# A change to a kernel

A Trainium2 kernel in Tile for eight cores. Each change is traced through the code before it is run; then its result is given, and at the end why.

## The inputs

From the reference program:

~~~python
kernel_name = 'mk_vit_tower_postln_d1_tok_img1024_r4_ba3360'
~~~

The reference program's inputs, by name, type and shape, before any split over the cores:

~~~text
x: bfloat16 [32, 3, 96, 96]
L0_tok_W: bfloat16 [256, 768]
L0_tok_b: bfloat16 [256]
L0_attn_bv_q: bfloat16 [16, 16]
L0_attn_bv_k: bfloat16 [16, 16]
L0_attn_bv_v: bfloat16 [16, 16]
L0_ffn_gate_w: bfloat16 [8, 256]
L0_ffn_gate_b: bfloat16 [8]
L0_ffn_w1: bfloat16 [8, 256, 352]
L0_ffn_b1: bfloat16 [8, 352]
L0_ffn_w3: bfloat16 [8, 256, 352]
L0_ffn_b3: bfloat16 [8, 352]
L0_ffn_w2: bfloat16 [8, 352, 256]
L0_ffn_b2: bfloat16 [8, 256]
L0_ffn_sw1: bfloat16 [256, 352]
L0_ffn_sb1: bfloat16 [352]
L0_ffn_sw3: bfloat16 [256, 352]
L0_ffn_sb3: bfloat16 [352]
L0_ffn_sw2: bfloat16 [352, 256]
L0_ffn_sb2: bfloat16 [256]
~~~

## The kernel

This version passes the check below.

~~~python
import numpy as np
import ml_dtypes
import concourse.bass as bass
import concourse.tile as tile
from concourse import mybir
from concourse.libnrt import (
    PhysicalAddress,
    get_dma_mask_from_physical,
    logical_to_physical_core_id,
)
F32 = mybir.dt.float32
BF = mybir.dt.bfloat16
ACT = mybir.ActivationFunctionType
OP = mybir.AluOpType
AX = mybir.AxisListType
NT = 144
NE, H, D = 8, 352, 256
NG = 9
EPS = 1e-5
def input_shard_spec():
    return {"x": (("core_a", "core_b", "hbm"), None, None, None)}
def _consts():
    c = np.zeros((128, 166), np.float32)
    c[:, :128] = np.eye(128)
    k = np.arange(128) % 64
    q = np.arange(36)
    c[:, 128:164] = (k[:, None] <= q[None, :]) & (k[:, None] < 36)
    par = (np.arange(128) // 16) % 2
    c[:, 164] = par == 0
    c[:, 165] = par == 1
    return c.astype(ml_dtypes.bfloat16)
def kernel(tc, ins, outs):
    nc = tc.nc
    ET = mybir.EngineType
    whole = lambda t: t[tuple(slice(None) for _ in t.shape)]
    ins = {k: whole(t) for k, t in ins.items()}
    out = whole(outs[0])
    with (
        tc.sbuf_pool(name="sb", bufs=1) as sb,
        tc.psum_pool(name="ps", bufs=1) as ps,
        tc.manual_schedule(engines={ET.PE, ET.Activation, ET.DVE, ET.Pool, ET.SP}),
    ):
        body(tc, nc, ins, out, sb, ps)
def body(tc, nc, ins, out, sb, ps):
    x = ins["x"]
    PE, V, S, G, SP = nc.tensor, nc.vector, nc.scalar, nc.gpsimd, nc.sync
    cst_d = nc.inline_tensor(_consts(), name="cst_table")
    cst = sb.tile([128, 166], BF, name="cst")
    wn = sb.tile([128, 2, 768], BF, name="wn")
    er = sb.tile([3, 256], BF, name="er")
    svr = sb.tile([128, 256], BF, name="svr")
    xs = sb.tile([72, 1536], BF, name="xs")
    SP.dma_start(out=xs[:], in_=x.rearrange("b c (h p) w -> (b c h) (p w)", p=16))
    S.dma_start(out=wn[:], in_=ins["L0_tok_W"].rearrange("(k p) d -> p k d", p=128))
    G.dma_start(out=cst[:], in_=cst_d[:, :])
    dum = sb.tile([128, 1], F32, name="dum")
    V.memset(dum[:], 0.0)
    S.activation(dum[:], dum[:], ACT.Silu)
    S.dma_start(out=er[0:1, :], in_=ins["L0_tok_b"].unsqueeze(0))
    S.dma_start(out=er[1:2, :], in_=ins["L0_attn_bv_q"].rearrange("h d -> (h d)").unsqueeze(0))
    S.dma_start(out=er[2:3, :], in_=ins["L0_attn_bv_k"].rearrange("h d -> (h d)").unsqueeze(0))
    S.dma_start(out=svr[:], in_=ins["L0_attn_bv_v"].rearrange("h d -> (h d)").partition_broadcast(128))
    sw1 = sb.tile([128, 2, H], BF, name="sw1")
    sw3 = sb.tile([128, 2, H], BF, name="sw3")
    sw2 = sb.tile([128, 3, D], BF, name="sw2")
    w1a = sb.tile([128, 2, NE, H], BF, name="w1a")
    w3a = sb.tile([128, 2, NE, H], BF, name="w3a")
    w2a = sb.tile([128, NE, 3, D], BF, name="w2a")
    SP.dma_start(out=sw1[:], in_=ins["L0_ffn_sw1"].rearrange("(k p) h -> p k h", p=128))
    SP.dma_start(out=sw3[:], in_=ins["L0_ffn_sw3"].rearrange("(k p) h -> p k h", p=128))
    for i in range(4):
        e0, e1 = 2 * i, 2 * i + 2
        for k in range(2):
            for t, nm in ((w1a, "L0_ffn_w1"), (w3a, "L0_ffn_w3")):
                SP.dma_start(out=t[:, k, e0:e1, :],
                             in_=ins[nm][e0:e1, k * 128:(k + 1) * 128, :].rearrange("e p h -> p e h"))
        if i == 0:
            SP.dma_start(out=sw2[:, 0:2, :], in_=ins["L0_ffn_sw2"][0:256, :].rearrange("(c p) d -> p c d", p=128))
            SP.dma_start(out=sw2[0:96, 2, :], in_=ins["L0_ffn_sw2"][256:352, :])
        for e in range(e0, e1):
            SP.dma_start(out=w2a[:, e, 0:2, :], in_=ins["L0_ffn_w2"][e, 0:256, :].rearrange("(c p) d -> p c d", p=128))
        SP.dma_start(out=w2a[0:96, e0:e1, 2, :], in_=ins["L0_ffn_w2"][e0:e1, 256:352, :].rearrange("e p d -> p e d"))
    gw = sb.tile([8, 256], BF, name="gw")
    br = sb.tile([9, 2, H], BF, name="br")
    gbr = sb.tile([128, 8], BF, name="gbr")
    b2r = sb.tile([9, 256], BF, name="b2r")
    wz = sb.tile([128, 512], BF, name="wz")
    V.memset(wz[:], 0.0)
    pT = sb.tile([128, 2, 3, 4, 64], BF, name="pT")
    V.memset(pT[:], 0.0)
    ones = sb.tile([1, 128], BF, name="ones")
    V.memset(ones[:], 1.0)
    kT = sb.tile([128, 2, 4, 64], F32, name="kT")
    V.memset(kT[:, :, :, 36:64], 0.0)
    ident = cst[:, 0:128]
    parm = cst[:, 164:166]
    identf = sb.tile([128, 128], F32, name="identf")
    V.tensor_copy(identf[:], ident)
    maskf = sb.tile([128, 36], F32, name="maskf")
    V.tensor_copy(maskf[:], cst[:, 128:164])
    G.dma_start(out=gw[:], in_=ins["L0_ffn_gate_w"][:, :])
    G.dma_start(out=br[0:8, 0, :], in_=ins["L0_ffn_b1"][:, :])
    G.dma_start(out=br[0:8, 1, :], in_=ins["L0_ffn_b3"][:, :])
    G.dma_start(out=br[8:9, 0, :], in_=ins["L0_ffn_sb1"].unsqueeze(0))
    G.dma_start(out=br[8:9, 1, :], in_=ins["L0_ffn_sb3"].unsqueeze(0))
    G.dma_start(out=gbr[:], in_=ins["L0_ffn_gate_b"].partition_broadcast(128))
    G.dma_start(out=b2r[0:8, :], in_=ins["L0_ffn_b2"][:, :])
    G.dma_start(out=b2r[8:9, :], in_=ins["L0_ffn_sb2"].unsqueeze(0))
    epst = sb.tile([128, 1], F32, name="epst")
    G.memset(epst[:], EPS)
    nhalf = sb.tile([128, 1], F32, name="nhalf")
    G.memset(nhalf[:], -0.5)
    every = [sb.tile([72, 8, 256], BF, name=f"every{p}") for p in range(2)]
    for p in range(2):
        G.memset(every[p][:], 0.0)
    xfT = sb.tile([128, 2, 2, 128], F32, name="xfT")
    rw = sb.tile([128, 2, 9], BF, name="rw")
    G.memset(rw[:], 1.0)
    zt = [sb.tile([128, 3, NT], BF, name=f"zt{i}") for i in range(NG)]
    for i in range(NG):
        G.memset(zt[i][96:128, 2, :], 0.0)
    def spin(n, tag):
        warm = ps.tile([128, 512], F32, name="warm", tag=tag, bufs=4 if tag == "A" else 1)
        for i in range(n):
            PE.matmul(warm[:], wz[:, 0:128], wz[:], start=True, stop=True)
    spin(9, "R1")
    xr = sb.tile([72, 2, 6, 128], BF, name="xr")
    for hf in range(2):
        V.tensor_copy(xr[:, hf].rearrange("r w (p q) -> r p w q", p=8),
                      xs[:].rearrange("r (f p w q) -> r f p w q", f=2, p=8, w=6)[:, hf])
    for hf in range(2):
        pps = ps.tile([128, 6, 4, 3, 6], BF, name="pps", tag="A", bufs=4)
        for w in range(6):
            PE.transpose(pps[:, w].rearrange("p b c h -> p (b c h)"), xr[:, hf, w, :], ident[0:72, 0:72])
        for c in range(3):
            cp = V.tensor_copy if hf == 0 else S.copy
            cp(pT[:, hf, c, :, 0:36].rearrange("p b (h w) -> p b h w", w=6),
               pps[:, :, :, c, :].rearrange("p w b h -> p b h w"))
    wT = sb.tile([128, 2, 3, 256], BF, name="wT")
    for hf, cs in ((0, (0, 1, 2)), (1, (0, 1)), (1, (2,))):
        n = len(cs)
        wps = ps.tile([128, n, 256], BF, name="wps", tag="A" if n > 1 else "B1", bufs=4 if n > 1 else 1)
        for c in cs:
            for e in range(2):
                PE.transpose(wps[:, c - cs[0], e * 128:(e + 1) * 128],
                             wn[:, e, c * 256 + hf * 128:c * 256 + hf * 128 + 128], ident)
        cp = S.copy if n == 2 else V.tensor_copy
        cp(wT[:, hf, cs[0]:cs[0] + n], wps[:])
    spin(1, "R0")
    cps = ps.tile([128, 2, 3], F32, name="cps", tag="B0")
    for c in range(2):
        PE.matmul(cps[:, c, :], er[:, c * 128:(c + 1) * 128], ident[0:3, 0:3], start=True, stop=True)
    spin(1, "R0")
    ec = sb.tile([128, 2, 3], F32, name="ec")
    V.tensor_copy(ec[:], cps[:])
    tokb = lambda c: ec[:, c, 0:1]
    sg = sb.tile([128, 2, 2], F32, name="sg")
    S.activation(sg[:], ec[:, :, 1:3], ACT.Sign)
    msk = sb.tile([128, 2, 2], F32, name="msk")
    for c in range(2):
        V.tensor_scalar(msk[:, c, :], parm, sg[:, c, 0:1], sg[:, c, 1:2], OP.mult, OP.mult)
    qT = sb.tile([128, 2, 2, NT], F32, name="qT")
    pieces = [(hf, c) for hf in range(2) for c in range(3)]
    hpss = [ps.tile([128, NT], F32, name="hps", tag=f"B{e}") for e in range(2)]
    for hf in range(2):
        for e in range(2):
            for c in range(3):
                PE.matmul(hpss[e][:].rearrange("p (b t) -> p b t", b=4), wT[:, hf, c, e * 128:(e + 1) * 128],
                          pT[:, hf, c, :, 0:36], start=(hf == 0 and c == 0), stop=(hf == 1 and c == 2))
    for e in (1, 0):
        h4 = hpss[e][:].rearrange("p (b t) -> p b t", b=4)
        if e == 0:
            S.activation(kT[:, e, :, 0:36], h4, ACT.Identity, bias=tokb(e))
        else:
            V.tensor_scalar(kT[:, e, :, 0:36], h4, tokb(e), None, OP.add)
    q4 = lambda e, par: qT[:, e, par, :].rearrange("p (b t) -> p b t", b=4)
    S.activation(q4(1, 0), kT[:, 1, :, 0:36], ACT.Copy, scale=msk[:, 1, 0:1])
    for e, par in ((0, 0), (0, 1), (1, 1)):
        V.tensor_scalar(q4(e, par), kT[:, e, :, 0:36], msk[:, e, par:par + 1], None, OP.mult)
    svh = sb.tile([128, 256], F32, name="svh")
    S.activation(svh[:], svr[:], ACT.Sign)
    R = []
    vt = sb.tile([128, 2, 256], F32, name="vt")
    def rows(p):
        r = ps.tile([128, 256], F32, name=f"R{p}", tag=f"R{p}")
        R.append(r)
        PE.matmul(r[:], ones[:], er[0:1, :], start=True, stop=False)
        for n, (hf, c) in enumerate(pieces):
            PE.matmul(r[:], pT[:, hf, c, 2 * p:2 * p + 2, :].rearrange("p b t -> p (b t)"), wT[:, hf, c, :],
                      start=False, stop=(n == 5))
        V.scalar_tensor_tensor(vt[:, p, :], r[:], 0.5, svh[:], OP.mult, OP.mult)
    rows(0)
    at = []
    for j in range(4):
        s_ = ps.tile([128, 2, 2, 2, 36], F32, name=f"S{j}", tag="A", bufs=4)
        for s in range(2):
            for p in range(2):
                for c in range(2):
                    i = 2 * p + s
                    PE.matmul(s_[64 * s:64 * s + 64, p, c, :, :], kT[32 * j:32 * j + 32, c, i, :],
                              qT[32 * j:32 * j + 32, c, :, 36 * i:36 * i + 36],
                              start=True, stop=True, tile_position=(32 * j, 64 * s), skip_group_check=True)
        a = sb.tile([128, 8, 36], F32, name=f"at{j}")
        S.activation(a[:], s_[:].rearrange("p a b c q -> p (a b c) q"), ACT.Tanh, scale=0.5)
        V.scalar_tensor_tensor(a[:], a[:], 1.0, maskf[:].unsqueeze(1).broadcast_to((128, 8, 36)), OP.add, OP.mult)
        at.append(a[:].rearrange("p (a b c) q -> p a b c q", a=2, b=2))
    rows(1)
    bps = ps.tile([128, 70], F32, name="bps", tag="B0")
    def tail_columns():
        for m in range(2):
            for c in range(3):
                n = 128 if c < 2 else 96
                PE.matmul(bps[0:n, (m * 3 + c) * 9:(m * 3 + c) * 9 + 9], br[:, m, c * 128:c * 128 + n], ident[0:9, 0:9], start=True, stop=True)
        for c in range(2):
            PE.matmul(bps[:, 54 + c * 8:62 + c * 8], gw[:, c * 128:(c + 1) * 128], ident[0:8, 0:8], start=True, stop=True)
    cb = sb.tile([128, 2, 3, 9], F32, name="cb")
    gwT = sb.tile([128, 2, 8], F32, name="gwT")
    G.memset(cb[:], 0.0)
    stat = sb.tile([128, 2, 6], F32, name="stat")
    mv = sb.tile([128, 2, 2], F32, name="mv")
    rs1 = sb.tile([128, 2], F32, name="rs1")
    xf = sb.tile([128, 2, 256], F32, name="xf")
    nmr = sb.tile([128, 1], F32, name="nmr")
    for p in range(2):
        for j in range(4):
            for c in range(2):
                for par in range(2):
                    hd = c * 8 + j * 2 + par
                    for s in range(2):
                        PE.matmul(R[p][64 * s:64 * s + 36, hd * 16:hd * 16 + 16],
                                  at[j][64 * s:64 * s + 64, p, c, par, :],
                                  vt[64 * s:64 * s + 64, p, hd * 16:hd * 16 + 16],
                                  start=False, stop=True, tile_position=(64 * s, 64 * s), skip_group_check=True)
        if p == 0:
            tail_columns()
        else:
            spin(5, "B1")
        V.bn_stats(stat[:, p, :], R[p][:])
        V.bn_aggr(mv[:, p, :], stat[:, p, :])
        V.tensor_scalar(mv[:, p, 1:2], mv[:, p, 1:2], EPS, None, OP.add)
        G.tensor_tensor(rs1[:, p:p + 1], mv[:, p, 1:2], nhalf[:], OP.pow)
        if p == 0:
            V.tensor_copy(gwT[:], bps[:, 54:70].rearrange("p (c e) -> p c e", c=2))
            V.tensor_scalar(nmr[:], mv[:, 0, 0:1], rs1[:, 0:1], -1.0, OP.mult, OP.mult)
            S.copy(cb[:, :, 0:2, :], bps[:, 0:54].rearrange("p (m c e) -> p m c e", m=2, c=3)[:, :, 0:2, :])
            S.copy(cb[0:96, :, 2, :], bps[0:96, 0:54].rearrange("p (m c e) -> p m c e", m=2, c=3)[:, :, 2, :])
            S.activation(xf[:, 0, :], R[0][:], ACT.Identity, bias=nmr[:], scale=rs1[:, 0:1])
    V.tensor_scalar(xf[:, 1, :], R[1][:], mv[:, 1, 0:1], rs1[:, 1:2], OP.subtract, OP.mult)
    xT = sb.tile([128, 2, NT], BF, name="xT")
    lg = ps.tile([128, 2, 8], F32, name="lg", tag="R0")
    def logits(p):
        for c in range(2):
            PE.matmul(lg[:, p, :], xfT[:, c, p, :], gwT[:, c, :], start=(c == 0), stop=(c == 1))
    tps = [ps.tile([128, 2, 128], F32, name="tp", tag=f"B{1 - p}") for p in range(2)]
    xTv = xT[:].rearrange("p c (a s t) -> p c a s t", a=2, t=36)
    for p in range(2):
        for c in range(2):
            PE.transpose(tps[p][:, c, :], xf[:, p, c * 128:(c + 1) * 128], identf[:])
        tv = tps[p][:].rearrange("p c (s t) -> p c s t", t=64)[:, :, :, 0:36]
        if p == 0:
            S.copy(xfT[:, :, 0, :], tps[0][:])
            S.copy(xTv[:, :, 0], xfT[:, :, 0, :].rearrange("p c (s t) -> p c s t", t=64)[:, :, :, 0:36])
        else:
            V.tensor_copy(xTv[:, :, 1], tv)
            S.copy(xfT[:, :, 1, :], tps[1][:])
    with tc.collective(replica_groups=[list(range(8))], shared_outs=[every[0][:], every[1][:]], sems=2) as cc:
        order = [8] + list(range(8))
        def mats(e):
            if e == 8:
                return sw1, sw3
            return w1a[:, :, e, :], w3a[:, :, e, :]
        h1 = [sb.tile([128, NT], F32, name=f"h1_{i}") for i in range(9)]
        sts = [sb.tile([128, 3, NT], BF, name=f"st{i}") for i in range(NG)]
        hts = [sb.tile([128, 3, NT], BF, name=f"ht{i}") for i in range(NG)]
        hp = {}
        def up_pe(g, which=(0, 1)):
            a1, a3 = mats(order[g])
            if g not in hp:
                tags = (("B1", 1), ("R0", 1)) if g % 3 == 2 else (("A", 4), ("A", 4))
                hp[g] = [ps.tile([128, 3, NT], F32, name=f"hp{m}", tag=t, bufs=n) for m, (t, n) in zip((1, 3), tags)]
            for z in which:
                t, a = hp[g][z], (a1, a3)[z]
                for c in range(3):
                    n = 128 if c < 2 else 96
                    for k in range(2):
                        PE.matmul(t[0:n, c, :], a[:, k, c * 128:c * 128 + n], xT[:, k, :], start=(k == 0), stop=(k == 1))
        def up_h1(g, chunks=(0, 1, 2)):
            for c in chunks:
                n = 128 if c < 2 else 96
                S.activation(h1[(3 * g + c) % 9][0:n, :], hp[g][0][0:n, c, :], ACT.Identity,
                             bias=cb[0:n, 0, c, order[g]:order[g] + 1])
        def up_z(g, chunks=(0, 1, 2)):
            for c in chunks:
                n = 128 if c < 2 else 96
                V.scalar_tensor_tensor(zt[g][0:n, c, :], hp[g][1][0:n, c, :], cb[0:n, 1, c, order[g]:order[g] + 1],
                                       h1[(3 * g + c) % 9][0:n, :], OP.add, OP.mult)
        def up_elem(g):
            up_h1(g)
            up_z(g)
        def up_silu(g, q=slice(0, 3)):
            S.activation(sts[g][:, q, :], zt[g][:, q, :], ACT.Silu)
        def gate(g, pieces=(slice(0, 3),), silu=True):
            for q in pieces:
                n = q.stop - q.start
                if silu:
                    up_silu(g, q)
                if g > 0:
                    (G if g in (2, 4, 6) else V).tensor_tensor(hts[g][:, q, :], sts[g][:, q, :],
                                    Rb[:, order[g], :].unsqueeze(1).broadcast_to((128, n, NT)), OP.mult)
        Y = ps.tile([128, 2, NT], F32, name="Y", tag="R1")
        def down(g):
            e = order[g]
            h = sts[g] if g == 0 else hts[g]
            for c in range(3):
                n = 128 if c < 2 else 96
                a2 = sw2[0:n, c, :] if e == 8 else w2a[0:n, e, c, :]
                for d in range(2):
                    PE.matmul(Y[:, d, :], a2[:, d * 128:(d + 1) * 128], h[0:n, c, :],
                              start=(g == 0 and c == 0 and d == 0), stop=False, skip_group_check=True)
        Rb = sb.tile([128, NE, NT], BF, name="Rb")
        logits(0)
        up_pe(0, (0,))
        up_h1(0)
        logits(1)
        up_pe(0, (1,))
        up_pe(1)
        up_pe(2)
        small = lambda name, shape=(128, 2, 8): sb.tile(list(shape), F32, name=name)
        wide = lambda t: t.unsqueeze(2).broadcast_to((128, 2, 8))
        mx, sm = small("mx", (128, 2)), small("sm", (128, 2))
        xm, th, den, ex, sc, bs, m8 = (small(n) for n in ("xm", "th", "den", "ex", "sc", "bs", "m8"))
        V.tensor_reduce(mx[:], lg[:], axis=AX.X, op=OP.max)
        V.tensor_tensor(xm[:], lg[:], wide(mx[:]), OP.subtract)
        S.activation(th[:], xm[:], ACT.Tanh, scale=0.5)
        up_h1(1)
        up_z(0, (0,))
        V.tensor_scalar(den[:], th[:], -1.0, 1.0, OP.mult, OP.add)
        up_z(0, (1,))
        V.reciprocal(den[:], den[:])
        V.scalar_tensor_tensor(ex[:], th[:], 1.0, den[:], OP.add, OP.mult)
        up_z(0, (2,))
        V.tensor_reduce(sm[:], ex[:], axis=AX.X, op=OP.add)
        up_pe(3)
        up_z(1, (0,))
        V.reciprocal(sm[:], sm[:])
        V.tensor_tensor(sc[:], ex[:], wide(sm[:]), OP.mult)
        V.tensor_tensor(bs[:], sc[:], gbr[:].unsqueeze(1).broadcast_to((128, 2, 8)), OP.add)
        up_z(1, (1,))
        for p in range(2):
            V.max(m8[:, p, :], bs[:, p, :])
        gate(0)
        up_h1(2)
        up_z(1, (2,))
        for p in range(2):
            V.scalar_tensor_tensor(rw[:, p, 0:8], bs[:, p, :], m8[:, p, 1:2], sc[:, p, :], OP.is_ge, OP.mult)
        up_silu(1)
        up_pe(4)
        down(0)
        def weights(b):
            n = min(3, 8 - 3 * b)
            rp = ps.tile([128, 3, NT], F32, name="rp", tag="B0")
            for i in range(n):
                for p in range(2):
                    PE.matmul(rp[:, i, 72 * p:72 * p + 72], rw[:, p, 3 * b + i:3 * b + i + 1].broadcast_to((128, 128)),
                              ident.rearrange("k (s t) -> k s t", t=64)[:, :, 0:36], start=True, stop=True)
            V.tensor_copy(Rb[:, 3 * b:3 * b + n, :], rp[:, 0:n, :])
        weights(0)
        up_z(2)
        up_pe(5)
        up_h1(3)
        up_silu(2)
        gate(1, silu=False)
        gate(2, silu=False)
        up_z(3)
        down(1)
        weights(1)
        rwp = ps.tile([9, 2, 128], BF, name="rwp", tag="B0")
        for p in range(2):
            PE.transpose(rwp[:, p, :], rw[:, p, :], ident)
        rwT = sb.tile([9, NT], BF, name="rwT")
        V.tensor_copy(rwT[:].rearrange("e (i t) -> e i t", t=36),
                      rwp[:].rearrange("e a (s t) -> e (a s) t", t=64)[:, :, 0:36])
        for g in range(2, NG):
            if g + 2 < NG:
                up_elem(g + 2)
            if g + 1 < NG - 1:
                gate(g + 1)
            elif g + 1 < NG:
                gate(g + 1, [slice(c, c + 1) for c in range(3)])
            if g + 4 < NG:
                up_pe(g + 4)
            if g == 2:
                weights(2)
            if g == 3:
                for d in range(2):
                    PE.matmul(Y[:, d, :], b2r[:, d * 128:(d + 1) * 128], rwT[:], start=False, stop=False, skip_group_check=True)
            down(g)
        S.activation(dum[:], epst[:], ACT.Sqrt)
        yT = sb.tile([128, 2, 2, 72], F32, name="yT")
        fin = [sb.tile([72, 256], BF, name=f"fin{p}") for p in range(2)]
        stat2 = sb.tile([72, 2, 6], F32, name="stat2")
        mv2 = sb.tile([72, 2, 2], F32, name="mv2")
        rs2 = sb.tile([72, 2], F32, name="rs2")
        F = []
        for p in range(2):
            V.tensor_tensor(yT[:, :, p, :].rearrange("p c (s t) -> p c s t", t=36),
                            Y[:].rearrange("p c (a s t) -> p c a s t", a=2, t=36)[:, :, p],
                            xfT[:, :, p, :].rearrange("p c (s t) -> p c s t", t=64)[:, :, :, 0:36], OP.add)
            f = ps.tile([72, 256], F32, name="F", tag=f"{'BR'[p]}0")
            F.append(f)
            for c in range(2):
                PE.transpose(f[:, c * 128:(c + 1) * 128], yT[:, c, p, :], identf[:])
        for p in range(2):
            V.bn_stats(stat2[:, p, :], F[p][:])
        for p in range(2):
            V.bn_aggr(mv2[:, p, :], stat2[:, p, :])
            S.activation(rs2[:, p:p + 1], mv2[:, p, 1:2], ACT.Sqrt, bias=epst[0:72, :])
        for p in range(2):
            V.reciprocal(rs2[:, p:p + 1], rs2[:, p:p + 1])
            V.tensor_scalar(fin[p][:], F[p][:], mv2[:, p, 0:1], rs2[:, p:p + 1], OP.subtract, OP.mult)
        for arm in tc.SwitchCoreId([mybir.EngineType.Pool], n=128):
            base = arm.logical - arm.logical % 8
            phys = [logical_to_physical_core_id(base + r, arm.node_id_4) for r in range(8)]
            masks = [get_dma_mask_from_physical(p, phys[0]) for p in phys]
            rank = arm.logical % 8
            if rank == 0:
                cc.wait_entry_barrier(synchronizes=[every[0][:], every[1][:]])
                for p in range(2):
                    cc.wait_inc(cc.sems[p], sum(bin(m).count("1") for m in masks[1:]), acquire=[every[p][:]])
                continue
            dst = PhysicalAddress.from_phys(phys[0])
            for p in range(2):
                cc.remote_dma(every[p][:, rank], fin[p][:], remote_sem=cc.sems[p], pid=dst.pnc, routing_id=dst.rid,
                              dma_engine_mask=masks[rank])
    ov = out.rearrange("(r a s) t d -> a (s t) r d", a=2, s=2)
    for p in range(2):
        S.dma_start(out=ov[p, :, 0], in_=fin[p][:])
        SP.dma_start(out=ov[p, :, 1:8], in_=every[p][:, 1:8])
~~~

## The check

Each version is built for the chip and then run in the instruction-level simulator with its race detector on. The run must end, and the outputs must be finite and agree with the reference within bounds. A version can fail by a data race, a semaphore race, a deadlock, NaN or inf, wrong values, a read of memory that it has not written, or a refusal by the build. The simulator fills memory that was never written with NaN and refuses most reads of bytes that still belong to an earlier tile. Tile gives a tile its slot at its first write; tiles of one tag take their slots in the order in which the code first writes them, while other ready work may be reordered; a deadlock over slots is found when the kernel is built. The race detector takes semaphore waits and drains, with what follows from them, as order. Queue order serves between TensorE's matmuls and transposes, except in the row-tile case below; on another engine it does not order a compute instruction's write after an earlier compute instruction's read, whatever the distance. It also counts as data races, when nothing orders them, two engines on one PSUM bank and 32-partition quadrant, reads included; two matmuls from different row tiles of one tiling mode into one bank and quadrant; and two Pool instructions in which different Q7 cores both read or both write the same 16 partitions, the cores being counted from each operand's start partition. A wait on an engine's compute instruction covers its earlier compute instructions. Most reads of SBUF or PSUM bytes last written under another tensor's name are refused, padding included.

## Change 1, to the kernel above

~~~diff
--- before.py
+++ after.py
@@ -2,6 +2,7 @@
 import ml_dtypes
 import concourse.bass as bass
 import concourse.tile as tile
+from concourse.masks import make_identity
 from concourse import mybir
 from concourse.libnrt import (
     PhysicalAddress,
@@ -20,14 +21,13 @@
 def input_shard_spec():
     return {"x": (("core_a", "core_b", "hbm"), None, None, None)}
 def _consts():
-    c = np.zeros((128, 166), np.float32)
-    c[:, :128] = np.eye(128)
+    c = np.zeros((128, 38), np.float32)
     k = np.arange(128) % 64
     q = np.arange(36)
-    c[:, 128:164] = (k[:, None] <= q[None, :]) & (k[:, None] < 36)
+    c[:, 0:36] = (k[:, None] <= q[None, :]) & (k[:, None] < 36)
     par = (np.arange(128) // 16) % 2
-    c[:, 164] = par == 0
-    c[:, 165] = par == 1
+    c[:, 36] = par == 0
+    c[:, 37] = par == 1
     return c.astype(ml_dtypes.bfloat16)
 def kernel(tc, ins, outs):
     nc = tc.nc
@@ -45,21 +45,28 @@
     x = ins["x"]
     PE, V, S, G, SP = nc.tensor, nc.vector, nc.scalar, nc.gpsimd, nc.sync
     cst_d = nc.inline_tensor(_consts(), name="cst_table")
-    cst = sb.tile([128, 166], BF, name="cst")
+    cst = sb.tile([128, 38], BF, name="cst")
     wn = sb.tile([128, 2, 768], BF, name="wn")
     er = sb.tile([3, 256], BF, name="er")
     svr = sb.tile([128, 256], BF, name="svr")
     xs = sb.tile([72, 1536], BF, name="xs")
     SP.dma_start(out=xs[:], in_=x.rearrange("b c (h p) w -> (b c h) (p w)", p=16))
-    S.dma_start(out=wn[:], in_=ins["L0_tok_W"].rearrange("(k p) d -> p k d", p=128))
-    G.dma_start(out=cst[:], in_=cst_d[:, :])
+    for c in range(3):
+        S.dma_start(out=wn[:, :, c * 256:(c + 1) * 256],
+                    in_=ins["L0_tok_W"][:, c * 256:(c + 1) * 256].rearrange("(k p) d -> p k d", p=128))
+    identb = sb.tile([128, 128], BF, name="identb")
+    ident = identb[:]
+    make_identity(nc, ident)
+    identf = sb.tile([128, 128], F32, name="identf")
+    G.tensor_copy(identf[:], ident)
+    SP.dma_start(out=er[0:1, :], in_=ins["L0_tok_b"].unsqueeze(0))
+    SP.dma_start(out=er[1:2, :], in_=ins["L0_attn_bv_q"].rearrange("h d -> (h d)").unsqueeze(0))
+    SP.dma_start(out=er[2:3, :], in_=ins["L0_attn_bv_k"].rearrange("h d -> (h d)").unsqueeze(0))
     dum = sb.tile([128, 1], F32, name="dum")
     V.memset(dum[:], 0.0)
-    S.activation(dum[:], dum[:], ACT.Silu)
-    S.dma_start(out=er[0:1, :], in_=ins["L0_tok_b"].unsqueeze(0))
-    S.dma_start(out=er[1:2, :], in_=ins["L0_attn_bv_q"].rearrange("h d -> (h d)").unsqueeze(0))
-    S.dma_start(out=er[2:3, :], in_=ins["L0_attn_bv_k"].rearrange("h d -> (h d)").unsqueeze(0))
-    S.dma_start(out=svr[:], in_=ins["L0_attn_bv_v"].rearrange("h d -> (h d)").partition_broadcast(128))
+    S.activation(dum[:], dum[:], ACT.Tanh)
+    G.dma_start(out=cst[:], in_=cst_d[:, :])
+    G.dma_start(out=svr[:], in_=ins["L0_attn_bv_v"].rearrange("h d -> (h d)").partition_broadcast(128))
     sw1 = sb.tile([128, 2, H], BF, name="sw1")
     sw3 = sb.tile([128, 2, H], BF, name="sw3")
     sw2 = sb.tile([128, 3, D], BF, name="sw2")
@@ -92,12 +99,8 @@
     V.memset(ones[:], 1.0)
     kT = sb.tile([128, 2, 4, 64], F32, name="kT")
     V.memset(kT[:, :, :, 36:64], 0.0)
-    ident = cst[:, 0:128]
-    parm = cst[:, 164:166]
-    identf = sb.tile([128, 128], F32, name="identf")
-    V.tensor_copy(identf[:], ident)
+    parm = cst[:, 36:38]
     maskf = sb.tile([128, 36], F32, name="maskf")
-    V.tensor_copy(maskf[:], cst[:, 128:164])
     G.dma_start(out=gw[:], in_=ins["L0_ffn_gate_w"][:, :])
     G.dma_start(out=br[0:8, 0, :], in_=ins["L0_ffn_b1"][:, :])
     G.dma_start(out=br[0:8, 1, :], in_=ins["L0_ffn_b3"][:, :])
@@ -110,8 +113,8 @@
     G.memset(epst[:], EPS)
     nhalf = sb.tile([128, 1], F32, name="nhalf")
     G.memset(nhalf[:], -0.5)
-    every = [sb.tile([72, 8, 256], BF, name=f"every{p}") for p in range(2)]
-    for p in range(2):
+    every = [sb.tile([72, 4, 256], BF, name=f"every{p}") for p in range(4)]
+    for p in range(4):
         G.memset(every[p][:], 0.0)
     xfT = sb.tile([128, 2, 2, 128], F32, name="xfT")
     rw = sb.tile([128, 2, 9], BF, name="rw")
@@ -123,7 +126,7 @@
         warm = ps.tile([128, 512], F32, name="warm", tag=tag, bufs=4 if tag == "A" else 1)
         for i in range(n):
             PE.matmul(warm[:], wz[:, 0:128], wz[:], start=True, stop=True)
-    spin(9, "R1")
+    spin(5, "R1")
     xr = sb.tile([72, 2, 6, 128], BF, name="xr")
     for hf in range(2):
         V.tensor_copy(xr[:, hf].rearrange("r w (p q) -> r p w q", p=8),
@@ -136,21 +139,22 @@
             cp = V.tensor_copy if hf == 0 else S.copy
             cp(pT[:, hf, c, :, 0:36].rearrange("p b (h w) -> p b h w", w=6),
                pps[:, :, :, c, :].rearrange("p w b h -> p b h w"))
-    wT = sb.tile([128, 2, 3, 256], BF, name="wT")
-    for hf, cs in ((0, (0, 1, 2)), (1, (0, 1)), (1, (2,))):
-        n = len(cs)
-        wps = ps.tile([128, n, 256], BF, name="wps", tag="A" if n > 1 else "B1", bufs=4 if n > 1 else 1)
-        for c in cs:
+    wT = sb.tile([128, 3, 2, 256], BF, name="wT")
+    for c in range(3):
+        wps = ps.tile([128, 2, 256], BF, name="wps", tag="B1" if c == 2 else "A", bufs=1 if c == 2 else 4)
+        for hf in range(2):
             for e in range(2):
-                PE.transpose(wps[:, c - cs[0], e * 128:(e + 1) * 128],
+                PE.transpose(wps[:, hf, e * 128:(e + 1) * 128],
                              wn[:, e, c * 256 + hf * 128:c * 256 + hf * 128 + 128], ident)
-        cp = S.copy if n == 2 else V.tensor_copy
-        cp(wT[:, hf, cs[0]:cs[0] + n], wps[:])
-    spin(1, "R0")
+        cp = S.copy if c == 1 else V.tensor_copy
+        cp(wT[:, c], wps[:])
+    V.tensor_copy(maskf[:], cst[:, 0:36])
     cps = ps.tile([128, 2, 3], F32, name="cps", tag="B0")
     for c in range(2):
         PE.matmul(cps[:, c, :], er[:, c * 128:(c + 1) * 128], ident[0:3, 0:3], start=True, stop=True)
-    spin(1, "R0")
+    R = [ps.tile([128, 256], F32, name=f"R{p}", tag=f"R{p}") for p in range(2)]
+    for p in range(2):
+        PE.matmul(R[p][:], ones[:], er[0:1, :], start=True, stop=False)
     ec = sb.tile([128, 2, 3], F32, name="ec")
     V.tensor_copy(ec[:], cps[:])
     tokb = lambda c: ec[:, c, 0:1]
@@ -160,13 +164,12 @@
     for c in range(2):
         V.tensor_scalar(msk[:, c, :], parm, sg[:, c, 0:1], sg[:, c, 1:2], OP.mult, OP.mult)
     qT = sb.tile([128, 2, 2, NT], F32, name="qT")
-    pieces = [(hf, c) for hf in range(2) for c in range(3)]
     hpss = [ps.tile([128, NT], F32, name="hps", tag=f"B{e}") for e in range(2)]
-    for hf in range(2):
+    for c in range(3):
         for e in range(2):
-            for c in range(3):
-                PE.matmul(hpss[e][:].rearrange("p (b t) -> p b t", b=4), wT[:, hf, c, e * 128:(e + 1) * 128],
-                          pT[:, hf, c, :, 0:36], start=(hf == 0 and c == 0), stop=(hf == 1 and c == 2))
+            for hf in range(2):
+                PE.matmul(hpss[e][:].rearrange("p (b t) -> p b t", b=4), wT[:, c, hf, e * 128:(e + 1) * 128],
+                          pT[:, hf, c, :, 0:36], start=(c == 0 and hf == 0), stop=(c == 2 and hf == 1))
     for e in (1, 0):
         h4 = hpss[e][:].rearrange("p (b t) -> p b t", b=4)
         if e == 0:
@@ -179,15 +182,13 @@
         V.tensor_scalar(q4(e, par), kT[:, e, :, 0:36], msk[:, e, par:par + 1], None, OP.mult)
     svh = sb.tile([128, 256], F32, name="svh")
     S.activation(svh[:], svr[:], ACT.Sign)
-    R = []
     vt = sb.tile([128, 2, 256], F32, name="vt")
     def rows(p):
-        r = ps.tile([128, 256], F32, name=f"R{p}", tag=f"R{p}")
-        R.append(r)
-        PE.matmul(r[:], ones[:], er[0:1, :], start=True, stop=False)
-        for n, (hf, c) in enumerate(pieces):
-            PE.matmul(r[:], pT[:, hf, c, 2 * p:2 * p + 2, :].rearrange("p b t -> p (b t)"), wT[:, hf, c, :],
-                      start=False, stop=(n == 5))
+        r = R[p]
+        for c in range(3):
+            for hf in range(2):
+                PE.matmul(r[:], pT[:, hf, c, 2 * p:2 * p + 2, :].rearrange("p b t -> p (b t)"), wT[:, c, hf, :],
+                          start=False, stop=(c == 2 and hf == 1))
         V.scalar_tensor_tensor(vt[:, p, :], r[:], 0.5, svh[:], OP.mult, OP.mult)
     rows(0)
     at = []
@@ -205,7 +206,8 @@
         V.scalar_tensor_tensor(a[:], a[:], 1.0, maskf[:].unsqueeze(1).broadcast_to((128, 8, 36)), OP.add, OP.mult)
         at.append(a[:].rearrange("p (a b c) q -> p a b c q", a=2, b=2))
     rows(1)
-    bps = ps.tile([128, 70], F32, name="bps", tag="B0")
+    S.activation(dum[:], epst[:], ACT.Sqrt)
+    bps = ps.tile([128, 70], F32, name="bps", tag="A", bufs=4)
     def tail_columns():
         for m in range(2):
             for c in range(3):
@@ -231,21 +233,20 @@
                                   at[j][64 * s:64 * s + 64, p, c, par, :],
                                   vt[64 * s:64 * s + 64, p, hd * 16:hd * 16 + 16],
                                   start=False, stop=True, tile_position=(64 * s, 64 * s), skip_group_check=True)
-        if p == 0:
+        if p == 1:
             tail_columns()
-        else:
             spin(5, "B1")
         V.bn_stats(stat[:, p, :], R[p][:])
         V.bn_aggr(mv[:, p, :], stat[:, p, :])
-        V.tensor_scalar(mv[:, p, 1:2], mv[:, p, 1:2], EPS, None, OP.add)
-        G.tensor_tensor(rs1[:, p:p + 1], mv[:, p, 1:2], nhalf[:], OP.pow)
+        S.activation(rs1[:, p:p + 1], mv[:, p, 1:2], ACT.Sqrt, bias=epst[:])
+        V.reciprocal(rs1[:, p:p + 1], rs1[:, p:p + 1])
         if p == 0:
-            V.tensor_copy(gwT[:], bps[:, 54:70].rearrange("p (c e) -> p c e", c=2))
             V.tensor_scalar(nmr[:], mv[:, 0, 0:1], rs1[:, 0:1], -1.0, OP.mult, OP.mult)
-            S.copy(cb[:, :, 0:2, :], bps[:, 0:54].rearrange("p (m c e) -> p m c e", m=2, c=3)[:, :, 0:2, :])
-            S.copy(cb[0:96, :, 2, :], bps[0:96, 0:54].rearrange("p (m c e) -> p m c e", m=2, c=3)[:, :, 2, :])
             S.activation(xf[:, 0, :], R[0][:], ACT.Identity, bias=nmr[:], scale=rs1[:, 0:1])
+    S.activation(dum[:], epst[:], ACT.Tanh)
     V.tensor_scalar(xf[:, 1, :], R[1][:], mv[:, 1, 0:1], rs1[:, 1:2], OP.subtract, OP.mult)
+    V.tensor_copy(gwT[:], bps[:, 54:70].rearrange("p (c e) -> p c e", c=2))
+    bv = bps[:, 0:54].rearrange("p (m c e) -> p m c e", m=2, c=3)
     xT = sb.tile([128, 2, NT], BF, name="xT")
     lg = ps.tile([128, 2, 8], F32, name="lg", tag="R0")
     def logits(p):
@@ -257,13 +258,11 @@
         for c in range(2):
             PE.transpose(tps[p][:, c, :], xf[:, p, c * 128:(c + 1) * 128], identf[:])
         tv = tps[p][:].rearrange("p c (s t) -> p c s t", t=64)[:, :, :, 0:36]
-        if p == 0:
-            S.copy(xfT[:, :, 0, :], tps[0][:])
-            S.copy(xTv[:, :, 0], xfT[:, :, 0, :].rearrange("p c (s t) -> p c s t", t=64)[:, :, :, 0:36])
-        else:
-            V.tensor_copy(xTv[:, :, 1], tv)
-            S.copy(xfT[:, :, 1, :], tps[1][:])
-    with tc.collective(replica_groups=[list(range(8))], shared_outs=[every[0][:], every[1][:]], sems=2) as cc:
+        V.tensor_copy(xTv[:, :, p], tv)
+        S.copy(xfT[:, :, p, :], tps[p][:])
+    S.copy(cb[:, :, 0:2, :], bv[:, :, 0:2, :])
+    S.copy(cb[0:96, :, 2, :], bv[0:96, :, 2, :])
+    with tc.collective(replica_groups=[list(range(8))], shared_outs=[t[:] for t in every], sems=4) as cc:
         order = [8] + list(range(8))
         def mats(e):
             if e == 8:
@@ -363,15 +362,15 @@
                 for p in range(2):
                     PE.matmul(rp[:, i, 72 * p:72 * p + 72], rw[:, p, 3 * b + i:3 * b + i + 1].broadcast_to((128, 128)),
                               ident.rearrange("k (s t) -> k s t", t=64)[:, :, 0:36], start=True, stop=True)
-            V.tensor_copy(Rb[:, 3 * b:3 * b + n, :], rp[:, 0:n, :])
+            (S.copy if b == 0 else V.tensor_copy)(Rb[:, 3 * b:3 * b + n, :], rp[:, 0:n, :])
+        up_z(2)
+        up_h1(3)
         weights(0)
-        up_z(2)
         up_pe(5)
-        up_h1(3)
         up_silu(2)
+        up_z(3)
         gate(1, silu=False)
         gate(2, silu=False)
-        up_z(3)
         down(1)
         weights(1)
         rwp = ps.tile([9, 2, 128], BF, name="rwp", tag="B0")
@@ -417,6 +416,7 @@
             S.activation(rs2[:, p:p + 1], mv2[:, p, 1:2], ACT.Sqrt, bias=epst[0:72, :])
         for p in range(2):
             V.reciprocal(rs2[:, p:p + 1], rs2[:, p:p + 1])
+        for p in range(2):
             V.tensor_scalar(fin[p][:], F[p][:], mv2[:, p, 0:1], rs2[:, p:p + 1], OP.subtract, OP.mult)
         for arm in tc.SwitchCoreId([mybir.EngineType.Pool], n=128):
             base = arm.logical - arm.logical % 8
@@ -424,15 +424,18 @@
             masks = [get_dma_mask_from_physical(p, phys[0]) for p in phys]
             rank = arm.logical % 8
             if rank == 0:
-                cc.wait_entry_barrier(synchronizes=[every[0][:], every[1][:]])
+                cc.wait_entry_barrier(synchronizes=[t[:] for t in every])
                 for p in range(2):
-                    cc.wait_inc(cc.sems[p], sum(bin(m).count("1") for m in masks[1:]), acquire=[every[p][:]])
+                    for d in range(2):
+                        cc.wait_inc(cc.sems[2 * p + d], sum(bin(m).count("1") for m in masks[max(1, 4 * d):4 * d + 4]),
+                                    acquire=[every[2 * p + d][:]])
                 continue
             dst = PhysicalAddress.from_phys(phys[0])
             for p in range(2):
-                cc.remote_dma(every[p][:, rank], fin[p][:], remote_sem=cc.sems[p], pid=dst.pnc, routing_id=dst.rid,
+                cc.remote_dma(every[2 * p + rank // 4][:, rank % 4], fin[p][:], remote_sem=cc.sems[2 * p + rank // 4], pid=dst.pnc, routing_id=dst.rid,
                               dma_engine_mask=masks[rank])
     ov = out.rearrange("(r a s) t d -> a (s t) r d", a=2, s=2)
     for p in range(2):
         S.dma_start(out=ov[p, :, 0], in_=fin[p][:])
-        SP.dma_start(out=ov[p, :, 1:8], in_=every[p][:, 1:8])
+        SP.dma_start(out=ov[p, :, 1:4], in_=every[2 * p][:, 1:4])
+        SP.dma_start(out=ov[p, :, 4:8], in_=every[2 * p + 1][:])
~~~

### Trace

1. Hunks in order.
 - Import of `make_identity`.
 - `_consts` shrinks to 38 columns: mask 0:36, parity 36:38.
 - `cst` becomes [128, 38]. `wn` is loaded in three DMAs. `identb` and `identf` are built on Pool. The `er` loads move to SP; `svr` goes to Pool, where `cst` is now issued later. The first `dum` activation is Tanh.
 - `parm` and `maskf` move. `every` becomes four tiles [72, 4, 256]. `spin(9,"R1")` becomes 5.
 - `wT` becomes [128, 3, 2, 256], with one `wps` per c (tags A, A, B1). The two R0 spins go. Both `R` tiles get their bias matmul early.
 - The `hpss` and `rows` loops run c outermost.
 - `bps` moves from B0 to tag A, `tail_columns()` moves to p == 1, and `rs1` uses Sqrt plus reciprocal.
 - The `gwT`, `xTv`, `xfT` and `cb` copies are rearranged.
 - The collective has 4 shared outs and 4 semaphores. `weights(0)` copies on ScalarE and is issued later; `up_h1(3)` and `up_z(3)` move.
 - The `rs2` loop is split; sends, waits and output DMAs use halves.

2. Constants. `c[:, 0:36]` is read by `V.tensor_copy(maskf[:], cst[:, 0:36])`, and columns 36 and 37 by `parm = cst[:, 36:38]`. No read of `cst` beyond column 37 remains, since `ident` is now `identb[:]`. `maskf` is written after the `wT` copies and first read in the `at` loop, later on the same queue and under Tile's dependency. Closed.

3. Identity. Who writes `identb` before the first transpose? `make_identity(nc, ident)`, whose body is not printed; it receives a [128, 128] bf16 view. `G.tensor_copy(identf[:], ident)` follows, SBUF to SBUF, both from partition 0, so each Q7 core reads and writes its own 16 partitions. The Trainium skill (GPSIMD reference) warns that consecutive Pool instructions are no barrier between cores when a core reads partitions another wrote; this copy needs no such crossing, and Tile tracks the read anyway. `PE.transpose(..., ident[0:72, 0:72])` comes later. Nothing printed fails here.

4. Loads. The `wn` pieces cover columns 0:256, 256:512 and 512:768, all 768. The `er` rows 0, 1 and 2 are three disjoint DMAs, read whole by `cps` and row 0 by the `R` matmuls. `svr` is a bf16 broadcast without a cast, of the same kind as `gbr` on that queue. Closed by those slices.

5. `wT`. For c = 0, 1, 2 the transposes fill `wps[:, hf, e*128:(e+1)*128]` for hf and e in {0, 1}: all 512 bf16 columns, 1024 bytes, one bank. `cp(wT[:, c], wps[:])` fills [2, 256]. Readers use `wT[:, c, hf, ...]` against `pT[:, hf, c, ...]`: the index orders match. c = 2 takes B1, which hps e = 1 takes next.

6. `hpss`. For each e, six matmuls, first (c 0, hf 0) with start, last (c 2, hf 1) with stop. The two groups interleave, but in B0 and B1, separate banks, so neither start clears the other's bits. Same sum.

7. Early `R`. `PE.matmul(R[p][:], ones[:], er[0:1, :], start=True, stop=False)` writes R0 and R1. Does another start fall in those banks before `rows(p)`? R1's warm tile is written earlier, and the R0 spins are removed. Between come `hpss` (B tags) and, before `rows(1)`, the S tiles (A). The written bits survive, and `rows` accumulates with start=False. `ones` and `er` both have writers above. The question closes with correct sums.

8. Tag A. First writes run: pps twice, wps twice, S0 to S3, bps, hp0 both, hp1 both, hp3 both, and so on. bps needs a slot released by a Tanh read of an S tile, whose code precedes it. The fourth hp tile, `hp[1][1]`, may need bps's slot, released by `gwT` on VectorE and the two `cb` copies on ScalarE. Could that make a cycle? The `cb` copies follow `S.copy(xfT[:, :, p, :], tps[p][:])` on ScalarE, and those need transposes which PE issues before `logits(0)`. `up_h1(0)` follows the `cb` copies. No awaited instruction sits behind `up_pe(1)`. No cycle.

9. Single-slot tags. B0: cps, hps, tps[1], rp, rwp, F[0]. B1: wps, hps, warm, tps[0], hp2, hp5, hp8. R0: R[0], lg, hp2, hp5, hp8, F[1]. In each case the last readers precede the next first write: R[0] is last read by the `xf[:, 0, :]` activation, lg by `xm`. With four A slots, the eight banks are filled and not exceeded.

10. `bps` contents. Chunk 2 writes rows 0:96 only, and the read is `bv[0:96, :, 2, :]`; columns 54:70 are written on 128 rows. So no stale S bytes are read. `cb` rows 96:128 of chunk 2 keep the Pool memset. VectorE and ScalarE both read this bank, and both read `tps[p]`. The Trainium skill (PSUM page) makes read against read a collision too; Tile serializes same-bank pairs of two engines within a tensor, so each pair is ordered.

11. Statistics. `S.activation(rs1, mv[..1:2], Sqrt, bias=epst[:])` then `V.reciprocal`: 1/sqrt(var + EPS), the old value. EPS is no longer added in place, so it is applied once. `epst` is a 128-row Pool memset traced earlier, and `epst` also feeds the two added `dum` activations. The skill's ScalarE page advises exactly Sqrt with a VectorE reciprocal. `nhalf` is left written and unread, harmless.

12. `xTv[:, :, p]` and `tv` are both [128, 2, 2, 36]; both p now come straight from PSUM on VectorE. p = 0 previously passed through fp32 `xfT`, so the bf16 rounding is the same.

13. Gating order. ScalarE: `up_silu(1)`, `up_h1(3)`, the Rb copy, `up_silu(2)`. VectorE: `up_z(2)`, `up_z(3)`, gate(1). PE: up_pe(3), up_pe(4), down(0), weights(0), up_pe(5). `up_h1(3)` needs up_pe(3), whose slots need h1(0) and z(0), issued earlier. up_pe(4) needs h1(1) and z(1), also earlier. The Rb copy needs weights(0), behind only up_pe(4) and down(0). up_pe(5) needs z(2), now ahead of any Rb wait. `up_h1(3)` rewrites h1[0..2], last read by `up_z(0)`. gate(1) reads `Rb[:, 0]`, written by `S.copy`, legal from PSUM. No cycle.

14. Collective. Rank 1 sends to `every[2p][:, 1]` with sem 2p; rank 3 to index 3; rank 4 to `every[2p+1][:, 0]` with sem 2p+1; rank 7 to index 3. Waits: d = 0 sums `masks[1:4]`, ranks 1 to 3; d = 1 sums `masks[4:8]`, ranks 4 to 7. Each semaphore's senders are exactly those summed, so only the full count meets the wait. All four tiles are in `shared_outs` and in the entry barrier, which orders the zero memsets before remote writes.

15. Output. `ov[p, :, 0]`, `1:4` and `4:8` are disjoint and complete. `every[2p][:, 1:4]` and `every[2p+1][:]` are acquired by the matching waits; index 0 of the first half is never read. SBUF for `every` is unchanged, 4 × 2048 against 2 × 4096 bytes, and `identb`'s 256 bytes are what `cst` lost.

16. Weighing. The riskiest new access is bps in the rotating A slots, followed by the split semaphores. The first closes with the `cb` copies standing before `up_h1(0)` and depending on nothing behind `up_pe(1)`; the second with `masks[max(1, 4 * d):4 * d + 4]` matching `rank // 4`. The residue is the unprinted body of `make_identity`. The forecast is that the version passes.

Verdict before the run: it passes the check (chance of passing: 85 in 100).

### Result

The version passed the check.

## Why change 1 passed

A near version deadlocked:

~~~text
concourse.bass_interp.DeadlockException: Deadlock detected!
Tile tp_471 (needed by I-476, InstMatmult from kernel.py::259) is waiting for a slot of tag 'B0' of pool 'ps' (bufs=1); all of that tag's slots are held by bps_368.
If the tiles on a line above must be live at the same time, raise bufs= for their tag or give some of them another tag.
Core 0, ins I-477, InstMatmult from kernel.py::259 deadlocked waiting for instruction I-476, InstMatmult from kernel.py::259 to start in instruction I-477
Core 0, ins I-478, InstTensorCopy from kernel.py::261 deadlocked waiting for instruction I-477, InstMatmult from kernel.py::259 to complete in instruction I-478
[cut]
~~~

From that version to this one:

~~~diff
--- before.py
+++ after.py
@@ -208,5 +208,5 @@
     rows(1)
     S.activation(dum[:], epst[:], ACT.Sqrt)
-    bps = ps.tile([128, 70], F32, name="bps", tag="B0")
+    bps = ps.tile([128, 70], F32, name="bps", tag="A", bufs=4)
     def tail_columns():
         for m in range(2):
~~~

The change puts the `cb` copies, the last readers of `bps`, behind `S.copy(xfT[:, :, p, :], tps[p][:])` on ScalarE. That is safe only if no tile awaited by those earlier copies needs the slot of `bps`. The line that ensures it is `bps = ps.tile([128, 70], F32, name="bps", tag="A", bufs=4)`.

The near version kept `tag="B0"`. `tps[1]` takes `tag=f"B{1 - p}"`, which is B0 for p = 1. Its message says tile tp_471, needed by I-476, waits for a slot of B0 (bufs=1) held by bps_368. I-476 and I-477 are likely the two transposes into `tps[1]`, and I-478 likely `V.tensor_copy(xTv[:, :, p], tv)`. From the code, `S.copy` for p = 1 waits on those transposes, and the `cb` copies that would free `bps` stand behind it, so the wait closes on itself.

In the kernel before the change `bps` also had B0, but its `S.copy(cb...)` lines stood in the `if p == 0` block, before the `tps` transposes.

With tag A, the next tile that can need its slot is `hp[1][1]`, issued after those transposes, so the copies run first. The rule, a slot stays held until its last reader has run, is shown by the message and the code.

On a chip. No chip run of this version is shown, and a pass in the simulator leaves that open.

The trace in hindsight. Step 8 decided it: it followed the late `cb` copies and found none of their needs behind `up_pe(1)`; step 16 rightly named `bps` as the riskiest. Step 9 is false in "In each case the last readers precede the next first write": for R0, `up_pe(2)` is written before `V.tensor_tensor(xm[:], lg[:], ...)`, the last reader of `lg`. No cycle follows, as `xm` does not depend on `up_pe(2)`. Step 11 is false in "advises exactly Sqrt with a VectorE reciprocal": the ScalarE page gives reciprocal followed by Sqrt, while the code does Sqrt first. Step 3 rested on the unprinted body of `make_identity`; the pass settles that in the simulator only.

To carry over. When a change delays the last readers of a PSUM tile on an engine whose order `tc.manual_schedule` fixes, check whether any earlier instruction on that engine waits for a later tile of the same tag; with bufs=1 that closes a cycle.
